# A change to a kernel

A Trainium2 kernel in raw Bass. Each change is traced through the code before it is run; then its result is given, and at the end why.

## The inputs

From the reference program:

~~~python
kernel_name = 'mk_gnn_resnorm_d1_gnn_r8_8d9e11'
_drawn_inputs = setup_inputs
def setup_inputs(seed: int=0):
    np.random.seed(seed)
    _w = jnp.asarray
    def _rec_inputs():
        import jax
        import jax.numpy as jnp
        _gk = jax.random.key(seed)
        x = -0.000202 + 1 * jax.random.normal(jax.random.fold_in(_gk, 1), (6250, 256), jnp.float32)
        src = jax.random.randint(jax.random.fold_in(_gk, 2), (200000,), 0, 6250, jnp.int32)
        dst = jax.random.randint(jax.random.fold_in(_gk, 3), (200000,), 0, 6250, jnp.int32)
        _o = jnp.argsort(dst, stable=True)
        src = src[_o]
        dst = dst[_o]
        return (x, src, dst)
    x, src, dst = _rec_inputs()
    def _L0_gnn_setup():
        import jax, jax.numpy as jnp
        import numpy as np
        N_NODES = 3125
        N_EDGES = 50000
        D = 256
        key = jax.random.key(seed)
        k1, k2, k3, k4, k5 = jax.random.split(key, 5)
        feat = jax.random.normal(k1, (N_NODES, D), dtype=jnp.float32)
        src = jax.random.randint(k2, (N_EDGES,), 0, N_NODES, dtype=jnp.int32)
        dst = jax.random.randint(k3, (N_EDGES,), 0, N_NODES, dtype=jnp.int32)
        a = float(np.sqrt(6.0 / (D + D)))
        W1 = jax.random.uniform(k4, (D, D), minval=-a, maxval=a, dtype=jnp.float32)
        W2 = jax.random.uniform(k5, (D, D), minval=-a, maxval=a, dtype=jnp.float32)
        b = jnp.zeros((D,), dtype=jnp.float32)
        return {'feat': feat, 'W1': W1, 'W2': W2, 'b': b, 'src': src, 'dst': dst}
    _L0_gnn_all = _L0_gnn_setup()
    _L0_gnn_in = {k: v for k, v in _L0_gnn_all.items() if k in ('W1', 'W2', 'b')}
    del _L0_gnn_all
    return {'x': x, 'src': src, 'dst': dst, 'L0_gnn_W1': _L0_gnn_in['W1'], 'L0_gnn_W2': _L0_gnn_in['W2'], 'L0_gnn_b': _L0_gnn_in['b']}
def setup_inputs(seed=0):
    import zlib
    import numpy as np
    out = dict(_drawn_inputs(seed))
    spreads = {'L0_gnn_b': (0.0, 0.8)}
    factors = {'L0_gnn_W2': 5.306}
    for name, (base, spread) in spreads.items():
        noise = np.random.default_rng([zlib.crc32(name.encode()), seed]).standard_normal(out[name].shape)
        drawn = base * np.exp(spread * noise) if base else spread * noise
        out[name] = jnp.asarray(drawn.astype(out[name].dtype))
    for name, factor in factors.items():
        out[name] = (out[name] * factor).astype(out[name].dtype)
    return out
~~~

## The kernel

This version passes the check below. Parts that the changes do not touch are left out, as marked.

~~~python
from contextlib import ExitStack
import concourse.bass as bass
from concourse import mybir
F32 = mybir.dt.float32
BF16 = mybir.dt.bfloat16
I32 = mybir.dt.int32
U16 = mybir.dt.uint16
F16 = mybir.dt.float16
ALU = mybir.AluOpType
ACT = mybir.ActivationFunctionType
AX_X = mybir.AxisListType.X
P = 128
TILES = 8
RING = 4
QUARTERS = 4
W = 48
NEAR = 4
LAG = 2
LEAD = 2
GATHER_BLOCKS = 23
LIST_N = 4
LIST_T = 2
LISTS_W = 2
KEY_RING = 4
EROW = 64
PAD_ID = 8191
PARTS = 3
X_CHUNKS = 7
HT = 16
UNROLL = 20
FIRST_TURNS = 2
HI_RING = 4
STEP_LEAD = 8
SIGN_GROUPS = (4, 9, 14, 19)
HIGH_ON_ACT = (1, 3, 4, 6)
LOW_ON_DVE = ()
SPAN = 7
BATCH = 4
SLOTS = 8
def build(nc, x, src, dst, w1, w2, bias, out):
    N, D = x.shape
    E = src.shape[0]
    H = D // P
    BLOCKS = -(-N // P)
    BG = GATHER_BLOCKS
    BD = BLOCKS - BG
    ROWS_LAST = N - (BLOCKS - 1) * P
    HIST_GROUPS = -(-E // (P * HT * UNROLL)) * UNROLL
    GROUPS = BG * QUARTERS + 1
    TC = -(-HIST_GROUPS * HT // P)
    TT = TC * P
    GT = -(-(GROUPS + 1) // QUARTERS) * QUARTERS * TILES
    FULL_CHUNKS = E // (P * P)
    REST_ROWS, REST_EDGES = divmod(E - FULL_CHUNKS * P * P, P)
    BC = BLOCKS // X_CHUNKS
    WN = LISTS_W * LIST_N
    WT = LISTS_W * LIST_T
    WB = P // WN
    WQ = WB // QUARTERS
    SETS = -(-BD * WB * LISTS_W // P)
    WE = LIST_T * P
    WROWS = WE // EROW
    ND0 = BG * P
    LKEYS = LIST_N * BLOCKS
    KEYS = LISTS_W * LKEYS
    TAB = SETS * P * LIST_T
    assert TAB >= (BD * WB + 2 * WQ) * WT and SETS * LIST_N < P and E % EROW == 0
    ROW_CHUNKS = TC * P // EROW
    SET_N = P * LIST_N
    assert SET_N & (SET_N - 1) == 0
    TAKEN = GROUPS * TILES + SETS * WE + GROUPS
    y_dram = nc.dram_tensor("y_parts", [BLOCKS * P, PARTS * D], BF16, kind="Internal").ap()
    ctx = ExitStack()
    with ctx:
        def sb(name, shape, dt):
            return ctx.enter_context(nc.sbuf_tensor(name, shape, dt))
        def sem(name):
            return ctx.enter_context(nc.semaphore(name))
        ident = sb("ident", [P, P], F32)
        ones = sb("ones", [P, P], F32)
        ones_b = sb("ones_b", [P, 1], BF16)
        iota_f = sb("iota_f", [P, W], F32)
        iota_h = sb("iota_h", [P, LKEYS], F16)
        w1_sb = sb("w1_sb", [P, H, D], F32)
        w2_sb = sb("w2_sb", [P, H, D], F32)
        bias_sb = sb("bias_sb", [P, D], F32)
        idx_tab = sb("idx_tab", [P, GT], U16)
        rel = sb("rel", [P, GT], F16)
        base_i = sb("base_i", [1, GT // TILES], I32)
        key_tab = sb("key_tab", [P, TAB], F16)
        lo_tab = sb("lo_tab", [P, TAB], F16)
        rs = sb("rs", [P, BLOCKS], F32)
        yp_1 = sb("yp_1", [P, BLOCKS, PARTS * D + 2], BF16)
        yp = yp_1[:, :, 0:PARTS * D].rearrange("p b (k d) -> p b k d", k=PARTS)
        general = sb("general", [1, 1], I32)
# ... lines 96 to 110 left out
        with ph1:
            def sb1(name, shape, dt):
                return ph1.enter_context(nc.sbuf_tensor(name, shape, dt))
# ... lines 114 to 141 left out
            WWORDS = 2 * SETS * WE
# ... lines 143 to 145 left out
            free = words[:, 3 * WWORDS:].bitcast(F32)
            in_group = free[:, 0:GROUPS * TILES]
            in_window = free[:, GROUPS * TILES:GROUPS * TILES + SETS * WE]
            half_lo = words[:, -TT:].bitcast(F32)
            lo_step = words[:, -TT - HT * P:-TT].bitcast(BF16).rearrange("p (k t n) -> p k t n", k=2, t=HT)
            taken = free[:, GROUPS * TILES + SETS * WE:].bitcast(BF16)[:, 0:TAKEN]
            in_reach = words[0:1, -TT - HT * P - 3 * P:].bitcast(F32)[:, 0:GROUPS]
            assert GROUPS <= P and 3 * WWORDS + GROUPS * TILES + SETS * WE + TAKEN // 2 + 1 <= (
                BLOCKS * (PARTS * D + 2) // 2 - TT - HT * P - 3 * P)
            differ = words[:, -TT - HT * P - P:-TT - HT * P].bitcast(F32)
# ... lines 156 to 164 left out
            def ps1(name, shape):
                return ph1.enter_context(nc.psum_tensor(name, shape, F32))
# ... lines 167 to 172 left out
            total_ps = base_ps
            batches = [(s, c, min(4, TC - c)) for s in (1, 0) for c in range(0, TC, 4)]
            DST_BATCHES = len(batches) // 2
            assert UNROLL % HI_RING == 0 and (UNROLL - len(SIGN_GROUPS)) % 2 == 0 and len(SIGN_GROUPS) % 2 == 0
            assert SIGN_GROUPS[0] >= STEP_LEAD - HI_RING and all(b >= a + STEP_LEAD for a, b in
                                                                 zip(SIGN_GROUPS, SIGN_GROUPS[2:] + tuple(q + UNROLL for q in SIGN_GROUPS)))
            with nc.Block() as block:
                @block.sync
                def _(sp):
# ... lines 182 to 201 left out
                    for c in range(X_CHUNKS):
                        if c + 1 in LOW_ON_DVE:
                            sp.wait_ge(s_lo_dve, sum(i <= c + 1 for i in LOW_ON_DVE))
                        else:
                            sp.wait_ge(s_lo3, sum(i + 1 not in LOW_ON_DVE for i in range(c + 1)))
                        sp.dma_start(y_dram[c * BC * P:(c + 1) * BC * P, :].rearrange("(c p) d -> p c d", p=P),
                                     yp_1[:, c * BC:(c + 1) * BC, 0:PARTS * D]
# ... lines 209 to 211 left out
                def _(pool):
# ... lines 213 to 221 left out
                    nc.gpsimd.iota(thr_i[:, :], pattern=[[SET_N, SETS]], base=ND0, channel_multiplier=LIST_N)
                    nc.gpsimd.iota(held_i[0:1, :], pattern=[[P, GT // TILES // QUARTERS], [0, QUARTERS]], base=-LAG * P,
                                   channel_multiplier=0)
                    nc.gpsimd.iota(iota_i[:, :], pattern=[[1, LKEYS]], base=0, channel_multiplier=0)
# ... lines 226 to 245 left out
                    GE = GROUPS * TILES
                    m = [0]
                    def link(ins):
                        m[0] += 1
                        ins.then_inc(s_mask, 1)
                        pool.wait_ge(s_mask, m[0])
                    def within(mask, values, low, high):
                        link(nc.gpsimd.tensor_scalar(mask, values, low, high, ALU.max, ALU.min))
                        link(nc.gpsimd.tensor_tensor(mask, mask, values, ALU.subtract))
                        link(nc.gpsimd.tensor_scalar(mask, mask, 0.0, None, ALU.is_equal))
                    pool.wait_ge(s_near1, 1)
                    within(in_reach[:, :], near[0:1, 0:GROUPS], float(P), float(NEAR * P))
                    pool.wait_ge(s_rel, 1)
                    within(in_group[:, :], rel[:, 0:GE], 0.0, float(W - 1))
# ... lines 260 to 267 left out
                    for c in range(X_CHUNKS):
                        if c + 1 not in LOW_ON_DVE:
                            pool.wait_ge(s_mid, c + 1)
                            b = slice(c * BC, (c + 1) * BC)
# ... lines 272 to 274 left out
                def _(dve):
                    n = [0]
                    def link(ins):
                        n[0] += 1
                        ins.then_inc(s_setup, 1)
                        dve.wait_ge(s_setup, n[0])
# ... lines 281 to 301 left out
                    SHARE = ROW_CHUNKS // 2
# ... lines 303 to 319 left out
                    def factor_hots(j, q):
                        g = j * UNROLL + q
                        for k, n, hots in ((1, BLOCKS, hi_hot1), (0, P, lo_hot1)):
                            if k == 0 and q in SIGN_GROUPS:
                                continue
                            dve.wait_ge(s_hist, g + (1 if k == 1 else HI_RING - 1))
                            half = q % HI_RING if k == 1 else sum(i not in SIGN_GROUPS for i in range(q)) % 2
                            last = nc.vector.tensor_tensor(hots[:, half, :, :], iota_x[:, 0:n, :],
                                                           lohi[:, k, bass.ds(g * HT, HT)].unsqueeze(1)
                                                           .to_broadcast([P, n, HT]), ALU.is_equal)
                        last.then_inc(s_hot1, 1)
                    with nc.vector.Fori(0, FIRST_TURNS) as j:
                        for q in range(UNROLL):
                            factor_hots(j, q)
                    nc.vector.tensor_scalar(idx_tab[:, :], srcT[:, 0:GT], float(N - 1), None, ALU.min)
                    dve.wait_ge(s_basep, 1)
                    link(nc.vector.tensor_tensor(near[0:1, :], base_ps[0:1, 0:GT // TILES], held[0:1, :], ALU.subtract))
                    nc.vector.sem_inc(s_near1, 1)
                    nc.vector.tensor_scalar(base_i[0:1, :], near[0:1, :], 0.0, float(NEAR * P), ALU.max, ALU.min)
                    nc.vector.tensor_tensor(rel[:, :].rearrange("p (g t) -> p g t", t=TILES),
                                            dstT[:, 0:GT].rearrange("p (g t) -> p g t", t=TILES),
# ... lines 341 to 345 left out
                    for s in range(SETS):
                        last = nc.vector.tensor_scalar(wkey[:, 0, s, :], wedge[:, 1, s, :], thr[:, s:s + 1],
                                                       float(LIST_N), ALU.subtract, ALU.min)
                    link(last)
                    link(nc.vector.tensor_scalar(wkey[:, 0, :, :], wkey[:, 0, :, :], -1.0, float(BLOCKS),
# ... lines 351 to 358 left out
                    link(nc.vector.reduce_sum(total[0:1, :], total_ps[0:1, :], axis=AX_X))
                    nc.vector.tensor_scalar(general[0:1, :], total[0:1, :], float(E + GROUPS), None,
                                            ALU.not_equal).then_inc(s_flag, 1)
                    dve.wait_ge(s_histall, 1)
# ... lines 363 to 371 left out
                    for c in range(X_CHUNKS):
                        if c not in HIGH_ON_ACT:
                            for b in range(c * BC, (c + 1) * BC):
                                last = nc.vector.tensor_scalar(yp[:, b, 0, :], xs[:, b, :], rs[:, b:b + 1], None,
                                                               ALU.mult)
                            last.then_inc(s_hi, 1)
                            dve.wait_ge(s_hi, sum(i not in HIGH_ON_ACT for i in range(c + 1)))
                        else:
                            dve.wait_ge(s_hi_act, sum(i in HIGH_ON_ACT for i in range(c + 1)))
                        for b in range(c * BC, (c + 1) * BC):
# ... lines 382 to 405 left out
                    def steps(j):
                        for at, q in enumerate(SIGN_GROUPS):
                            g = j * UNROLL + q
                            act.wait_ge(s_hist, g - (STEP_LEAD - HI_RING - 1))
                            for t in range(HT):
                                last = nc.scalar.activation(lo_step[:, at % 2, t, :], iota_b[:, :], ACT.Sign,
                                                            bias=half_lo[:, bass.ds(g * HT + t, 1)])
                            last.then_inc(s_step, 1)
# ... lines 414 to 441 left out
                def _(pe):
                    pe.wait_ge(s_const, 1)
                    for b, (k, c, m) in enumerate(batches):
                        pe.wait_ge(s_edgef if k else s_edgef_src, 1)
                        if b >= 2:
                            pe.wait_ge(s_trc, b - 1)
# ... lines 448 to 465 left out
                    def histogram(j, q):
                        g = j * UNROLL + q
                        pe.wait_ge(s_hot1, g + 1)
                        if q in SIGN_GROUPS:
                            at = SIGN_GROUPS.index(q)
                            pe.wait_ge(s_step, j * len(SIGN_GROUPS) + (at + 1))
                        half = sum(i not in SIGN_GROUPS for i in range(q)) % 2
                        for t in range(HT):
                            if q in SIGN_GROUPS:
                                last = nc.tensor.matmul(step_ps[:, 0:BLOCKS], lo_step[:, at % 2, t, :],
                                                        hi_hot1[:, q % HI_RING, :, t], start=False, stop=False)
                            else:
                                last = nc.tensor.matmul(hist_ps[:, 0:BLOCKS], lo_hot1[:, half, :, t],
                                                        hi_hot1[:, q % HI_RING, :, t], start=False, stop=False)
# ... lines 480 to 500 left out
                    for at in range(0, TAKEN, 512):
                        n = min(512, TAKEN - at)
                        last = nc.tensor.matmul(total_ps[0:1, 0:n], ones_b[:, :], taken[:, at:at + n],
                                                start=(at == 0), stop=(at + n == TAKEN))
# ... lines 505 to 510 left out
        with ph2:
            def sb2(name, shape, dt):
                return ph2.enter_context(nc.sbuf_tensor(name, shape, dt))
            def ps2(name, shape, dt=F32):
                return ph2.enter_context(nc.psum_tensor(name, shape, dt))
# ... lines 516 to 551 left out
            s_grp = sem("s_grp")
            s_acc = sem("s_acc")
            s_spread = sem("s_spread")
            s_lo = sem("s_lo")
# ... lines 556 to 559 left out
            s_gb = sem("s_gb")
            s_near = sem("s_near")
            s_g0 = sem("s_g0")
            def pair(name):
                return [sem(f"{name}0"), sem(f"{name}1")]
# ... lines 565 to 568 left out
            CW = H * W
            STEPS = max(BG, BD - LEAD) + LAG
            LOOP = (LAG + 1, min(BG, BD - LEAD))
            SPLIT = [0] + [BLOCKS * i // (WB - 1) for i in range(WB)]
            def parts_of(j):
                if not isinstance(j, int):
                    return (QUARTERS, True, True, True, True)
                c = j + LEAD
                return (max(0, min(QUARTERS, GROUPS - j * QUARTERS)) if j >= 0 else 0, c < BD, 1 <= c <= BD,
                        LAG <= j < BG + LAG, LAG <= c < BD + LAG)
            def run(engine, step):
                for j in range(-LEAD, LOOP[0]):
                    step(j)
                with engine.Fori(*LOOP) as j:
                    step(j)
                for j in range(LOOP[1], STEPS):
                    step(j)
            def landed(j, q):
                return (j * (QUARTERS // RING) + (q // RING + 1)) * (16 * TILES)
            def turn(j, k):
                n = j - LAG + 1 - LEAD if k == 1 else j - LAG + 2 + LEAD
                return max(1, min(n, (BD, BG)[k] + 1)) if isinstance(j, int) else n
            def block_of(j, k):
                return j - LAG + k * BG
            with nc.Block() as block:
                @block.sync
                def _(sp):
                    def load(j, k):
                        b = block_of(j, k)
                        n = ROWS_LAST if isinstance(b, int) and b == BLOCKS - 1 else P
                        sp.dma_start(xb[0:n, k, :], x[bass.ds(b * P, n), :]).then_inc(s_xb[k], 16)
                    def finish(j, k, more):
                        b = block_of(j, k)
                        n = ROWS_LAST if isinstance(b, int) and b == BLOCKS - 1 else P
                        sp.wait_ge(s_o[k], j - LAG + 1)
                        sp.dma_start(out[bass.ds(b * P, n), :], o_sb[0:n, :]).then_inc(s_out[k], 16)
                        if more:
                            load(j + 1, k)
                        sp.wait_ge(s_out[k], (j - LAG) * 16 + 16)
                        sp.sem_inc(s_stored[k], 1)
                    def step(j):
                        for k in (1, 0):
                            if parts_of(j)[3 + k]:
                                finish(j + k * LEAD, k, not isinstance(j, int) or parts_of(j + 1)[3 + k])
                    def steps():
                        load(LAG, 1)
                        load(LAG, 0)
                        for k in range(2):
                            sp.sem_inc(s_stored[k], 1)
                        for j in range(LAG - LEAD, LAG):
                            step(j)
                        with nc.sync.Fori(LAG, LOOP[1]) as j:
                            step(j)
                        for j in range(LOOP[1], STEPS):
                            step(j)
                    steps()
                @block.gpsimd
                def _(pool):
                    def gathers(j, q):
                        pool.wait_ge(s_idx, j * QUARTERS + (q + 1))
                        nc.gpsimd.nop(nofuse=True)
                        pool.wait_ge(s_grp, j * QUARTERS + (q + 1))
                        nc.gpsimd.nop(nofuse=True)
                        for t in range(TILES):
                            nc.gpsimd.indirect_dma_start(
                                out=y_rows[:, q % RING, t, :], out_offset=None, in_=y_dram[:, :],
                                in_offset=bass.IndirectOffsetOnAxis(ap=idx8[:, q % RING, t:t + 1], axis=0)
                            ).then_inc(s_rows[q % RING], 16)
# ... lines 637 to 642 left out
                    nc.gpsimd.nop(nofuse=True)
                    with nc.gpsimd.Fori(0, GROUPS // QUARTERS) as j:
                        for q in range(QUARTERS):
                            gathers(j, q)
                    for g in range(GROUPS // QUARTERS * QUARTERS, GROUPS):
                        gathers(g // QUARTERS, g % QUARTERS)
                @block.scalar
                def _(act):
                    def copy_idx(j, q):
                        nc.scalar.copy(idx8[:, q % RING, :], idx_tab[:, bass.ds((j * QUARTERS + q) * TILES, TILES)]
                                       ).then_inc(s_idx, 1)
                    def spread(Q):
                        act.wait_ge(s_lo, Q + 1)
                        nc.scalar.copy(spread_lo[:, :, :],
                                       lo_tab[:, bass.ds(Q * (WQ * WT), WQ * WT)].unsqueeze(2)
                                       .to_broadcast([P, WQ * WT, P])).then_inc(s_spread, 1)
                    def keep_counts(j, i):
                        act.wait_ge(s_win, j * WB + (i + 3))
                        if i == 0:
                            act.wait_ge(s_dense, j + 1)
                        at = counts[:, bass.ds(j % 2, 1), :, i * WN:(i + 1) * WN].rearrange("p o s d -> p (o s) d")
                        nc.scalar.copy(at, win_ps[:, i % 2, 0:KEYS].rearrange("p (d s) -> p s d", s=BLOCKS)
                                       ).then_inc(s_cnt, 1)
                    def block_sums(j):
                        act.wait_ge(s_near, j)
                        act.wait_ge(s_g0, j - LAG + 1)
                        nc.scalar.copy(gb[:, :, :], gT[:, bass.ds((j % 2) * H, H), 0:P]).then_inc(s_gb, 1)
                        nc.scalar.copy(cb[0:1, :], cnt[0:1, bass.ds(j % 2, 1), 0:P].rearrange("p o n -> p (o n)")
                                       ).then_inc(s_gb, 1)
                    def copy_uvT(j, k):
                        act.wait_ge(s_uvT[k], j - LAG + 2)
                        act.wait_ge(s_prod[1 - k], turn(j, k))
                        nc.scalar.copy(uvT[:, :, :], uvT_ps[:, :].rearrange("p (h n) -> p h n", n=P)
                                       ).then_inc(s_uvc[k], 1)
                    def row_norm(j, k):
                        act.wait_ge(s_emb[k], j - LAG + 2)
                        nc.scalar.activation(ysum[:, k, :], emb[:, k, :], ACT.Square, accum_out=ss[:, k:k + 1]
                                             ).then_inc(s_sq[k], 1)
                        act.wait_ge(s_sq[k], j - LAG + 1)
                        nc.scalar.activation(nrm[:, k:k + 1], ss[:, k:k + 1], ACT.Sqrt).then_inc(s_norm[k], 1)
                    def row_std(j, k):
                        act.wait_ge(s_var[k], j - LAG + 1)
                        nc.scalar.activation(std[:, k:k + 1], veps[:, k:k + 1], ACT.Sqrt).then_inc(s_std[k], 1)
                    def step(j):
                        groups, windows, _, end0, end1 = parts_of(j)
                        c = j + LEAD
                        more = not isinstance(j, int) or c + 1 < BD
                        for q in range(QUARTERS):
                            for i in range(WQ):
                                if (q, i) == (2, 0) and end1:
# ... lines 693 to 705 left out
                                if (q, i) == (1, 2) and end0:
                                    copy_uvT(j, 0)
                                if i == 1 and windows and (q < QUARTERS - 1 or more):
                                    spread(c * QUARTERS + (q + 2))
                            if not isinstance(j, int) or 0 <= j and j * QUARTERS + q + RING < GROUPS:
                                act.wait_ge(s_rows[q % RING], landed(j, q))
                                copy_idx(j, q + RING)
# ... lines 713 to 718 left out
                def _(pe):
                    def group(j, q):
                        g = j * QUARTERS + q
                        pe.wait_ge(s_rows[q % RING], landed(j, q))
                        pe.wait_ge(s_hot, g + 1)
                        pe.wait_ge(s_acc, g + 1)
                        for h in range(H):
                            for t in range(TILES):
# ... lines 727 to 735 left out
                    def window(j, i):
                        if i % WQ == 0:
                            pe.wait_ge(s_lo, j * QUARTERS + (i // WQ + 2))
                        pe.wait_ge(s_key, j * WB + (i + 1))
                        pe.wait_ge(s_cnt, j * WB + (i + 1))
                        for t in range(WT):
                            at = t // LIST_T * LKEYS
                            last = nc.tensor.matmul(win_ps[:, i % 2, at:at + LKEYS],
                                                    lo_hot[:, (i // WQ) % 2, (i % WQ) * WT + t, :],
                                                    key_hot[:, i % KEY_RING, t, :],
                                                    start=(t % LIST_T == 0), stop=(t % LIST_T == LIST_T - 1))
                        last.then_inc(s_win, 1)
                    def product(j, i):
                        if i == 1:
                            if isinstance(j, int) and j == 1:
                                pe.wait_ge(s_zero, 1)
                            pe.wait_ge(s_cnt, j * WB + 2)
                            pe.wait_ge(s_uv[1], j)
                        for s in range(SPLIT[i], SPLIT[i + 1]):
                            lhsT = counts[:, bass.ds((j + 1) % 2, 1), s, :].rearrange("p o d -> p (o d)")
                            for m in range(PARTS) if s > 0 else reversed(range(PARTS)):
                                n = D + 1 if m == PARTS - 1 else D
                                last = nc.tensor.matmul(g_ps[:, 1, 0:n], lhsT, yp_1[:, s, m * D:m * D + n],
                                                        start=(s == 0 and m == PARTS - 1),
                                                        stop=(s == BLOCKS - 1 and m == PARTS - 1))
                        if i == WB - 1:
                            last.then_inc(s_dense, 1)
                    def turn_sums(j):
                        pe.wait_ge(s_gb, 2 * (j - LAG) + 2)
                        pe.wait_ge(s_uv[0], j - LAG + 1)
                        for h in range(H):
                            nc.tensor.transpose(g_ps[:, 0, h * P:(h + 1) * P], gb[:, h, :], ident[:, :])
                        nc.tensor.matmul(g_ps[:, 0, D:D + 1], cb[0:1, :], ones_b[0:1, 0:1],
                                         start=True, stop=True).then_inc(s_g0, 1)
                    def turn_uv(j, k):
                        pe.wait_ge(s_uv[k], j - LAG + 2)
                        pe.wait_ge(s_uvc[1 - k], turn(j, k))
                        for i in range(2):
                            for h in range(H):
                                last = nc.tensor.transpose(uvT_ps[:, (i * H + h) * P:(i * H + h + 1) * P],
                                                           uv[:, i, h * P:(h + 1) * P], ident[:, :])
                        last.then_inc(s_uvT[k], 1)
                    def weights(j, k):
                        pe.wait_ge(s_uvc[k], j - LAG + 2)
                        pe.wait_ge(s_emb[1 - k], turn(j, k))
                        for i, w in enumerate((w1_sb, w2_sb)):
                            for h in range(H):
                                last = nc.tensor.matmul(emb_ps[:, 0:D], uvT[:, i * H + h, :], w[:, h, :],
                                                        start=(i == 0 and h == 0), stop=(i == 1 and h == H - 1))
                        last.then_inc(s_prod[k], 1)
                    def step(j):
                        groups, windows, products, end0, end1 = parts_of(j)
                        c = j + LEAD
                        for q in range(QUARTERS):
                            if q < groups:
                                group(j, q)
                            for i in range(q * WQ, (q + 1) * WQ):
                                if windows:
                                    window(c, i)
                                if products:
                                    product(c, i)
                                if i == WQ - 1 and end0:
                                    turn_sums(j)
                                if i == 2 and end1:
                                    turn_uv(c, 1)
                                if i == WQ and end1:
                                    weights(c, 1)
                                if i == WQ + 1 and end0:
                                    turn_uv(j, 0)
                                if i == 2 * WQ - 1 and end0:
                                    weights(j, 0)
                    nc.tensor.sem_inc(s_grp, RING)
                    nc.tensor.sem_inc(s_win, 2)
                    nc.tensor.sem_inc(s_dense, 2)
                    nc.tensor.sem_inc(s_g0, 1)
                    for k in range(2):
                        nc.tensor.sem_inc(s_uvT[k], 1)
                        nc.tensor.sem_inc(s_prod[k], 1)
                    run(nc.tensor, step)
                @block.vector
                def _(dve):
                    def one_hots(j, q):
                        g = j * QUARTERS + q
                        dve.wait_ge(s_grp, g + (RING - 1))
                        nc.vector.tensor_tensor(hot[:, q % 2, :, :],
                                                iota_f[:, 0:W].unsqueeze(1).to_broadcast([P, TILES, W]),
                                                rel[:, bass.ds(g * TILES, TILES)].unsqueeze(2).to_broadcast([P, TILES, W]),
                                                ALU.is_equal).then_inc(s_hot, 1)
                    def accumulate(j, g, half):
                        if isinstance(g, int) and g == 0:
                            dve.wait_ge(s_zero, 1)
                        base = nc.vector.value_load(base_i[0:1, bass.ds(g, 1)], min_val=0, max_val=NEAR * P)
                        dve.wait_ge(s_grp, g + (RING + 1))
                        at = gT[:, bass.ds((j % 2) * H, H), bass.ds(base, W)]
                        nc.vector.tensor_tensor(at, at, grp_ps[:, half, 0:CW].rearrange("p (h w) -> p h w", h=H), ALU.add)
                        at = cnt[0:1, bass.ds(j % 2, 1), bass.ds(base, W)].rearrange("p o w -> p (o w)")
                        nc.vector.tensor_tensor(at, at, grp_ps[0:1, half, CW:CW + W], ALU.add).then_inc(s_acc, 1)
                        dve.wait_ge(s_acc, g + 3)
                    def move_on(j):
                        if not isinstance(j, int) or j > LAG:
                            dve.wait_ge(s_gb, 2 * (j - LAG))
                        keep = (NEAR - 1) * P + W
                        new, old = bass.ds((j % 2) * H, H), bass.ds(((j + 1) % 2) * H, H)
                        nc.vector.tensor_copy(gT[:, new, 0:keep], gT[:, old, P:P + keep])
                        nc.vector.tensor_copy(gT[:, new, keep:], zeros[:, :, :])
                        new, old = bass.ds(j % 2, 1), bass.ds((j + 1) % 2, 1)
                        nc.vector.tensor_copy(cnt[0:1, new, 0:keep], cnt[0:1, old, P:P + keep])
                        nc.vector.tensor_copy(cnt[0:1, new, keep:], zeros[0:1, 0:1, :]).then_inc(s_near, 1)
                        dve.wait_ge(s_near, j)
                    def place_hots(Q, half):
                        dve.wait_ge(s_spread, Q + 1)
                        if not isinstance(Q, int) or Q > 1:
                            dve.wait_ge(s_win, Q * WQ - (WQ - 2))
                        nc.vector.tensor_tensor(lo_hot[:, half, :, :],
                                                iota_h[:, 0:P].unsqueeze(1).to_broadcast([P, WQ * WT, P]),
                                                spread_lo[:, :, :], ALU.is_equal).then_inc(s_lo, 1)
                    def key_hots(j, i):
                        if not isinstance(j, int) or j * WB + i >= KEY_RING:
                            dve.wait_ge(s_win, j * WB + (i + 3 - KEY_RING))
                        for t in range(WT):
                            last = nc.vector.tensor_scalar(key_hot[:, i % KEY_RING, t, :], iota_h[:, :],
                                                           key_tab[:, bass.ds((j * WB + i) * WT + t, 1)], None,
                                                           ALU.is_equal)
                        last.then_inc(s_key, 1)
                    def sums(j, k):
                        b = block_of(j, k)
                        if k == 0:
                            dve.wait_ge(s_g0, j - LAG + 2)
                        else:
                            dve.wait_ge(s_dense, j + 1)
                        dve.wait_ge(s_xb[k], (j - LAG) * 16 + 16)
                        dve.wait_ge(s_uvT[1 - k], turn(j, k))
                        nc.vector.tensor_scalar(has[:, k:k + 1], g_ps[:, k, D:D + 1], 0.0, None, ALU.is_gt)
                        nc.vector.scalar_tensor_tensor(out=uv[:, 0, :], in0=g_ps[:, k, 0:D],
                                                       scalar=rs[:, bass.ds(b, 1)], in1=xb[:, k, :],
                                                       op0=ALU.mult, op1=ALU.add)
                        nc.vector.scalar_tensor_tensor(out=uv[:, 1, :], in0=g_ps[:, k, 0:D],
                                                       scalar=rs[:, bass.ds(b, 1)], in1=xb[:, k, :],
                                                       op0=ALU.mult, op1=ALU.mult).then_inc(s_uv[k], 1)
                    LINKS = 8
                    def link(ins, j, k, at):
                        ins.then_inc(s_v[k], 1)
                        dve.wait_ge(s_v[k], (j - LAG) * LINKS + at)
                    def embed(j, k):
                        dve.wait_ge(s_prod[k], j - LAG + 2)
                        link(nc.vector.scalar_tensor_tensor(out=emb[:, k, :], in0=emb_ps[:, 0:D], scalar=has[:, k:k + 1],
                                                            in1=bias_sb[:, :], op0=ALU.mult, op1=ALU.add), j, k, 1)
                        nc.vector.scalar_tensor_tensor(out=emb[:, k, :], in0=emb[:, k, :], scalar=0.01,
                                                       in1=emb[:, k, :], op0=ALU.mult, op1=ALU.max).then_inc(s_emb[k], 1)
                    def residual(j, k):
                        dve.wait_ge(s_norm[k], j - LAG + 1)
                        link(nc.vector.tensor_scalar(nrm[:, k:k + 1], nrm[:, k:k + 1], 1e-12, None, ALU.max), j, k, 2)
                        link(nc.vector.reciprocal(inv[:, k:k + 1], nrm[:, k:k + 1]), j, k, 3)
                        link(nc.vector.scalar_tensor_tensor(out=ysum[:, k, :], in0=emb[:, k, :], scalar=inv[:, k:k + 1],
                                                            in1=xb[:, k, :], op0=ALU.mult, op1=ALU.add), j, k, 4)
                        link(nc.vector.bn_stats(stats[:, k, :], ysum[:, k, :]), j, k, 5)
                        nc.vector.nop(nofuse=True)
                        link(nc.vector.bn_aggr(mv[:, k, :], stats[:, k, :]), j, k, 6)
                        nc.vector.tensor_scalar(veps[:, k:k + 1], mv[:, k, 1:2], 1e-5, None, ALU.add).then_inc(s_var[k], 1)
                    def layer_norm(j, k):
                        dve.wait_ge(s_std[k], j - LAG + 1)
                        link(nc.vector.reciprocal(rstd[:, k:k + 1], std[:, k:k + 1]), j, k, 7)
                        dve.wait_ge(s_stored[1 - k], turn(j, k))
                        nc.vector.tensor_scalar(o_sb[:, :], ysum[:, k, :], mv[:, k, 0:1], rstd[:, k:k + 1],
                                                ALU.subtract, ALU.mult).then_inc(s_o[k], 1)
                        nc.vector.sem_inc(s_v[k], 1)
                    def step(j):
                        groups, windows, _, end0, end1 = parts_of(j)
                        c = j + LEAD
                        for q in range(QUARTERS):
                            i = q * WQ
                            if windows:
                                key_hots(c, i)
                            if q < groups:
                                one_hots(j, q + 1)
                            if q == 1 and end0:
                                sums(j, 0)
                            if windows:
                                key_hots(c, i + 1)
                            if q == 0 and end1:
                                sums(c, 1)
                            if q == 3 and end1:
                                layer_norm(c, 1)
                            if q == 3 and end0:
                                residual(j, 0)
                            if windows:
                                key_hots(c, i + 2)
                            if windows and (q < QUARTERS - 1 or not isinstance(j, int) or c + 1 < BD):
                                place_hots(c * QUARTERS + (q + 1), (q + 1) % 2)
                            if not isinstance(j, int) or 0 < j * QUARTERS + q <= GROUPS:
                                accumulate(j - 1 if q == 0 else j, j * QUARTERS + q - 1, (q + 1) % 2)
                            if q == 0 and (not isinstance(j, int) or j > 0):
                                move_on(j)
                            if q == 2 and end1:
                                residual(c, 1)
                            if q == 2 and end0:
                                embed(j, 0)
                            if windows:
                                key_hots(c, i + 3)
                            if q == 1 and end1:
                                embed(c, 1)
                            if q == 3 and end0:
                                layer_norm(j, 0)
                    nc.vector.sem_inc(s_acc, 2)
                    nc.vector.sem_inc(s_lo, 1)
                    nc.vector.sem_inc(s_cnt, 2)
                    for k in range(2):
                        nc.vector.sem_inc(s_uv[k], 1)
                        nc.vector.sem_inc(s_uvc[k], 1)
                        nc.vector.sem_inc(s_emb[k], 1)
                    one_hots(0, 0)
                    place_hots(0, 0)
                    run(nc.vector, step)
        ph3 = ExitStack()
        with ph3:
            def sb3(name, shape, dt):
                return ph3.enter_context(nc.sbuf_tensor(name, shape, dt))
            def ps3(name, shape):
                return ph3.enter_context(nc.psum_tensor(name, shape, F32))
            PASSES = BLOCKS // SPAN
            NODES = SPAN * P
            LISTS = next(n for n in range(P, 0, -1) if E % n == 0 and E // n % (SLOTS * BATCH) == 0)
            EDGES = E // LISTS
            TURNS = EDGES // (SLOTS * BATCH)
            BATCHES = TURNS * SLOTS
            LINKS3 = 8
            assert PASSES * SPAN == BLOCKS
            p_src = sb3("p_src", [P, EDGES], I32)
            p_dsti = sb3("p_dsti", [P, EDGES], I32)
            p_dst = sb3("p_dst", [P, EDGES], F32)
            p_iotai = sb3("p_iotai", [P, NODES], I32)
            p_iota = sb3("p_iota", [P, NODES], F16)
            p_zeros = sb3("p_zeros", [P, D + 1], BF16)
            p_rownum = sb3("p_rownum", [P, SLOTS, BATCH], I32)
            p_rows = sb3("p_rows", [P, SLOTS, BATCH, PARTS * D], BF16)
            p_hot = sb3("p_hot", [P, 2, BATCH, NODES], F16)
            p_x = sb3("p_x", [P, D], F32)
            p_has = sb3("p_has", [P, 1], F32)
            p_uv = sb3("p_uv", [P, 2, D], F32)
            p_uvT = sb3("p_uvT", [P, 2 * H, P], F32)
            p_emb = sb3("p_emb", [P, D], F32)
            p_y = sb3("p_y", [P, D], F32)
            p_out = sb3("p_out", [P, D], F32)
            p_ss = sb3("p_ss", [P, 1], F32)
            p_norm = sb3("p_norm", [P, 1], F32)
            p_inv = sb3("p_inv", [P, 1], F32)
            p_stats = sb3("p_stats", [P, 6], F32)
            p_mv = sb3("p_mv", [P, 2], F32)
            p_veps = sb3("p_veps", [P, 1], F32)
            p_std = sb3("p_std", [P, 1], F32)
            p_rstd = sb3("p_rstd", [P, 1], F32)
            sum_ps = ps3("sum_ps", [P, SPAN, 512])
            turn_ps = ps3("turn_ps", [P, 512])
            q_pad = sem("q_pad"); q_edges = sem("q_edges"); q_iota = sem("q_iota"); q_setup = sem("q_setup")
            q_zeros = sem("q_zeros")
            q_num = sem("q_num")
            q_rows = [sem(f"q_rows{b}") for b in range(SLOTS)]
            q_hot = sem("q_hot")
            q_batch = sem("q_batch")
            q_move = sem("q_move")
            q_sums = sem("q_sums")
            q_x = sem("q_x"); q_uv = sem("q_uv"); q_turned = sem("q_turned"); q_uvT = sem("q_uvT")
            q_prod = sem("q_prod"); q_emb = sem("q_emb"); q_sq = sem("q_sq"); q_norm = sem("q_norm")
            q_v = sem("q_v"); q_var = sem("q_var"); q_std = sem("q_std"); q_out = sem("q_out")
            q_done = sem("q_done"); q_stored = sem("q_stored")
            def run_passes(engine, one_pass):
                with engine.Fori(0, PASSES - 1) as p:
                    one_pass(p)
                one_pass(PASSES - 1)
            def run_batches(engine, p, batch):
                with engine.Fori(0, TURNS) as t:
                    for b in range(SLOTS):
                        batch(p * TURNS + t, (p * TURNS + t) * SLOTS + b, b, t)
            def rows_of(p, i):
                return ROWS_LAST if isinstance(p, int) and p * SPAN + i == BLOCKS - 1 else P
            def when_general(engine):
                flag = engine.value_load(general[0:1, 0:1], min_val=0, max_val=1)
                return engine.If(flag > 0)
# ... lines 1014 to 1021 left out
                        def stores(p):
                            for i in range(SPAN):
                                at = p * (SPAN * P) + i * P
                                n = rows_of(p, i)
                                sp.dma_start(p_x[0:n, :], x[bass.ds(at, n), :]).then_inc(q_x, 16)
                                sp.wait_ge(q_out, p * SPAN + (i + 1))
                                sp.dma_start(out[bass.ds(at, n), :], p_out[0:n, :]).then_inc(q_done, 16)
                                sp.wait_ge(q_done, (p * SPAN + (i + 1)) * 16)
                                sp.sem_inc(q_stored, 1)
# ... lines 1031 to 1041 left out
                        def gathers(turn, n, slot, t):
                            pool.wait_ge(q_num, n + 1)
                            nc.gpsimd.nop(nofuse=True)
                            pool.wait_ge(q_batch, n + 1)
                            nc.gpsimd.nop(nofuse=True)
                            for k in range(BATCH):
                                nc.gpsimd.indirect_dma_start(
                                    out=p_rows[:, slot, k, :], out_offset=None, in_=y_dram[:, :],
                                    in_offset=bass.IndirectOffsetOnAxis(ap=p_rownum[:, slot, k:k + 1], axis=0)
                                ).then_inc(q_rows[slot], 16)
# ... lines 1052 to 1056 left out
                        def numbers(turn, n, slot, t):
                            act.wait_ge(q_batch, n + 1)
                            nc.scalar.copy(p_rownum[:, slot, :],
                                           p_src[:, bass.ds(t * (SLOTS * BATCH) + slot * BATCH, BATCH)]
                                           ).then_inc(q_num, 1)
# ... lines 1062 to 1079 left out
                        def batch(turn, n, slot, t):
                            pe.wait_ge(q_rows[slot], turn * (16 * BATCH) + 16 * BATCH)
                            pe.wait_ge(q_hot, n + 1)
                            for k in range(BATCH):
                                for i in range(SPAN):
                                    lhsT = p_hot[:, slot % 2, k, i * P:(i + 1) * P]
                                    for m in range(PARTS):
                                        nc.tensor.matmul(sum_ps[:, i, 0:D], lhsT, p_rows[:, slot, k, m * D:(m + 1) * D],
                                                         start=False, stop=False, skip_group_check=True)
                                    last = nc.tensor.matmul(sum_ps[:, i, D:D + 1], lhsT, ones_b[:, :],
                                                            start=False, stop=False, skip_group_check=True)
                            last.then_inc(q_batch, 1)
# ... lines 1092 to 1121 left out
                        def one_hots(turn, n, slot, t):
                            dve.wait_ge(q_batch, n + (SLOTS - 1))
                            for k in range(BATCH):
                                last = nc.vector.tensor_scalar(
                                    p_hot[:, slot % 2, k, :], p_iota[:, :],
                                    p_dst[:, bass.ds(t * (SLOTS * BATCH) + (slot * BATCH + k), 1)], None, ALU.is_equal)
                            last.then_inc(q_hot, 1)
                        def link(ins, n, at):
                            ins.then_inc(q_v, 1)
                            dve.wait_ge(q_v, n * LINKS3 + at)
# ... lines 1132 to 1178 left out
_INS = ['x', 'src', 'dst', 'L0_gnn_W1', 'L0_gnn_W2', 'L0_gnn_b']
def kernel(**inputs):
# ... lines 1181 to 1186 left out
    for name in _INS:
        a = _np.ascontiguousarray(inputs[name])
        arrays[f"in_{name}_dram"] = a
        args.append(nc.dram_tensor(f"in_{name}_dram", a.shape, _mybir.dt.from_np(a.dtype), kind="ExternalInput").ap())
    shape = tuple(inputs['x'].shape)
    args.append(nc.dram_tensor("out_0_dram", shape, _mybir.dt.float32, kind="ExternalOutput").ap())
# ... lines 1193 to 1196 left out
~~~

## The check

Each version is built for the chip and then run in the instruction-level simulator with its race detector on. The run must end, and the outputs must be finite and agree with the reference within bounds. A version can fail by a data race, a semaphore race, a deadlock, NaN or inf, wrong values, a read of memory that it has not written, or a refusal by the build. The simulator fills memory that was never written with NaN and refuses most reads of bytes that still belong to an earlier tile.

## Change 1, to the kernel above

~~~diff
--- before.py
+++ after.py
@@ -16,8 +16,8 @@
 W = 48
 NEAR = 4
 LAG = 2
-LEAD = 2
-GATHER_BLOCKS = 23
+LEAD = 3
+GATHER_BLOCKS = 22
 LIST_N = 4
 LIST_T = 2
 LISTS_W = 2
~~~

### Trace

1. The diff has one hunk. `LEAD` goes from 2 to 3: it touches `c = j + LEAD`, `turn`, `STEPS`, `LOOP`, and the prologue starts of `run` and of the sync queue. `GATHER_BLOCKS` goes from 23 to 22: it touches `BG`, `BD`, `GROUPS`, `GT`, `TAKEN`, `ND0`, the table widths and every phase-2 trip count.

2. Sizes. BLOCKS = 49, BG = 22, BD = 27, GROUPS = 89, WN = 8, WT = 4, WB = 16, WQ = 4. SETS = ceil(27·32/128) = 7, unchanged. TAB = 7·128·2 = 1792, and the assert needs (27·16 + 8)·4 = 1760, so it holds. GT = 92·8 = 736 (768 before); TAKEN = 712 + 1792 + 89 = 2593 (2629 before). Buffers shrink or stay, so no space sum is needed.

3. Table indices. `key_hots(26, 15)` reads column 431·4 + 3 = 1727. The last `spread` is c = 26, q = 2: Q = 108, columns 1728 to 1743, inside 1792. `one_hots(22, 1)` reads `rel` columns 712 to 719, inside 736. All are in bounds.

4. Step range. `STEPS = max(BG, BD - LEAD) + LAG` = max(22, 24) + 2 = 26. `LOOP` = (3, 22). Steps run j = -3..2 unrolled, 3..21 in the loop, 22..25 unrolled. At j = 21 there are 89 - 84 = 5 groups left, so four full quarters; c = 24 is below 27. The loop body is valid throughout. `end1` needs c = 2..28, so j = -1..25. `end0` needs `LAG <= j < BG + LAG`, so j = 2..23.

5. Do the alternation counts still match LEAD = 3? For k = 1 at c = 6 (j = 3), `turn` gives 6 - 2 + 1 - 3 = 2: the seed plus k = 0's block at j = 2. For k = 0 at j = 2, `turn` gives 2 - 2 + 2 + 3 = 5: the seed plus c = 2, 3, 4, 5. Both name the immediately preceding user of the shared buffer. The unrolled tail clamps to BG + 1 = 23 and BD + 1 = 28, which are the final counts. The alternation holds.

6. The sync queue starts at `range(LAG - LEAD, LAG)` = -1, 0, 1, so c = 2 is first. Its loop is 2..21; the last loop load is c = 25, block 45. Block 48 (c = 28) is reached with an integer index, so 106 rows are used. That part is sound.

7. Does the gather side end cleanly, now that BG + LAG = 24 is two short of STEPS = 26? The last `accumulate` is g = 88 at j = 22, q = 1, and it has its group. However `step` on the vector engine also has `if q == 0 and (not isinstance(j, int) or j > 0): move_on(j)`, with no upper bound. `move_on` waits `dve.wait_ge(s_gb, 2 * (j - LAG))`.

8. `s_gb` rises by two in each `block_sums`. The matching consumer, `turn_sums`, runs only under `end0`: j = 2..23, 22 times. If `block_sums` is gated the same way, `s_gb` ends at 44. At j = 24 the wait is 44 and is met. At j = 25 the wait is 46 and is never met. Old values: `end0` covered j = 2..24, giving 46, and j = 25 waited for exactly 46, so the old tail had no slack.

9. The call site of `block_sums` lies in the left-out part of the scalar `step`. Would an ungated call rescue it? `block_sums(24)` waits `s_g0` >= 23; the seed 1 plus 22 `turn_sums` is 23, so it would run and lift `s_gb` to 46. If ungated, `block_sums(25)` would then wait `s_g0` >= 24, which never arrives, and the scalar queue would stop instead. An `end0` gate or a call in every tail step therefore ends in a stall; a gate admitting j = 24 but not 25 is the only escape, and nothing printed suggests one.

10. Consequence on the vector queue at j = 25: `move_on` comes at q = 0, before `layer_norm(28, 1)` at q = 3. That result would raise `s_o[1]` for block 48, so sync waits in `finish(28, 1)` too. The Trainium skill's page on debugging hangs gives an unsatisfiable semaphore wait as a usual kernel-level cause.

11. Other places: the window, product and `counts` indices shown all run on c, so the odd LEAD does not break their parity. `gT` and `cnt` use j alone. No earlier race appears in the printed lines.

12. Weighing: the shortfall of two in `s_gb` is independent of schedule, and comes from STEPS exceeding BG + LAG by two. The forecast is a hang in the final phase-2 step, with the unseen gate of `block_sums` as the remaining doubt.

Verdict before the run: it deadlocks (chance of passing: 5 in 100).

### Result

The version deadlocked.

~~~text
DeadlockException: Deadlock detected!
simulate(): machine quiescent with 13 timeline(s) still parked — deadlock:
  The program has branches, so an instruction said to be still to come may never run.
  Core 0: DVE is stuck at I-10386 (TensorCopy, kernel.py:839): s_gb (Sem161) is 44 and must be >= 46. Everything found on this core that adds to it has run; ACT I-4228 (TensorCopy, kernel.py:670) is the last in program order.
  Core 0: PE is stuck at I-10422 (EventSemaphore, just before kernel.py:1012): barrier_Pool_Activation_PE_DVE_SP_release (Sem97) is 0 and must be >= 1. PL I-10429 (EventSemaphore, just before kernel.py:1012) would add 4, but c
~~~

## Trying a fix

Steps 7 and 8 found this fault: DVE in `move_on` finds `s_gb` at 44 where 46 is needed, the wait of j = 25. All found additions have run. The repair can end `move_on` with its last reader, at j = BG + LAG - 1 = 23.

~~~diff
--- before.py
+++ after.py
@@ -925,5 +925,5 @@
                             if not isinstance(j, int) or 0 < j * QUARTERS + q <= GROUPS:
                                 accumulate(j - 1 if q == 0 else j, j * QUARTERS + q - 1, (q + 1) % 2)
-                            if q == 0 and (not isinstance(j, int) or j > 0):
+                            if q == 0 and (not isinstance(j, int) or 0 < j < BG + LAG):
                                 move_on(j)
                             if q == 2 and end1:
~~~

The last `accumulate` is at j = 22, and the last sums taken from `gT` and `cnt` likely belong to j = 23, so `move_on` at 24 and 25 serves nothing. The vector queue can then finish `embed(28, 1)`, `residual` and `layer_norm`; `s_stored[0]` reaches its clamped 23. The risk is a left-out wait on `s_near` above 23, or a wrong value or race that the stall hid. Neither looks likely. Chance of passing: 88 in 100.

The patched version failed with a data race.

~~~text
RaceCondition: Single-core race (core 0)
WRITE(o_sb) without proper synchronization with prior op READ(o_sb) that updates s_out1 to 416, but this WRITE only waited on s_out1 >= 400. The prior op is SDMA packets on HWDGE queue of SP (qSPDynamicHW) engines 0,1,2,3,4,5,6,7,8,9,10,11,12,13,14,15 (#113 on engine 0).
Prior Instruction I-3346 :  SP DMACopy wait:S[s_o1]>=26 out=[dt.float32@out_0_dram_set+1540096:[[256, 128], [1, 256]]] in=[dt.float32@o_sb_set:[[256, 128], [1, 256]]] queue=qSPDynamicHW mode=Copy oob_is_err=True cce_op=AluOpType.bypass single_packet=False ant_dge_precooked=True  update:S[s_out1]+=16
[cut]
~~~

### A second try, on top of the first

The stall is gone and a race that it hid shows. The message, cut after the prior instruction, names the store of `o_sb` that lifts `s_out1` to 416, the 26th: c = 27, at j = 24. The write is `layer_norm(28, 1)` at j = 25. `end0` stops at j = 23, so two k = 1 blocks follow each other, while `dve.wait_ge(s_stored[1 - k], turn(j, k))` asks only for 23 stores of k = 0. The same pairing at the start is covered by the next full load, queued behind the store on the same rings. Block 48 loads 106 rows, which spread over 2 engines, leaving the other rings unordered; its issue proves only count 400. The write needs the preceding same-k store. `turn` serves other semaphores, so a second wait in `layer_norm` fits best.

~~~diff
--- before.py
+++ after.py
@@ -897,4 +897,5 @@
                         link(nc.vector.reciprocal(rstd[:, k:k + 1], std[:, k:k + 1]), j, k, 7)
                         dve.wait_ge(s_stored[1 - k], turn(j, k))
+                        dve.wait_ge(s_stored[k], j - LAG + 1)
                         nc.vector.tensor_scalar(o_sb[:, :], ysum[:, k, :], mv[:, k, 0:1], rstd[:, k:k + 1],
                                                 ALU.subtract, ALU.mult).then_inc(s_o[k], 1)
~~~

For c = 28 the new count is 27: the seed and the stores of c = 2 to 27, each confirmed through `s_out`. At c = 2 and j = 2 the seed meets it. The next increment needs this block's `s_o`, so it is ordered after the wait and no deadlock or semaphore race arises. `uv`, `uvT` and `emb_ps` of c = 27 are finished before `sums(28, 1)` by the vector queue's chain. A left-out line is the remaining doubt. Chance of passing: 90 in 100.

The patched version passed the check.

The run confirms both mends together; the patched version was not run on a chip. The new wait cures the race. Only c = 28 needs it; at c = 3 to 5 it asks for full completion where ring order sufficed. Nothing of the change is given up. The second cause's "only for 23 stores of k = 0" is off: 23 is the seed plus 22 stores. No further place shows.

## Why change 1 failed

A wait above the total of all increments is never met; this follows from the code's arithmetic. A chip would hang as well, as the Trainium skill's page on debugging hangs says of unsatisfiable semaphore waits. With 23 gather blocks the starting kernel's `s_gb` ended at 46, exactly what j = 25 asked for. `move_on` now ends at j = 23, where its wait is 42.

The second fault has its own rule: a buffer shared by two streams may be rewritten only after its actual last reader is done, and a count of the other stream proves that only while the streams alternate. Before the change, `layer_norm(27, 1)` at j = 25 waited for `s_stored[0]` of 24: the seed plus 23 stores, the last of them at j = 24. The sync queue confirms c = 26 before that store, so `o_sb` was covered. With `LEAD = 3` and 22 gather blocks, c = 27 and c = 28 have no k = 0 block between them.

The trace in hindsight. Steps 7 and 8 decided the first fault, and their counts hold, the old one without slack included. Steps 8 and 9 rested on the left-out call of `block_sums`; the first message shows that no call lifted `s_gb` for j = 24 or 25, so step 9's scalar stall is not what happened.

Step 5 missed the second fault. Its "The unrolled tail clamps to BG + 1 = 23 and BD + 1 = 28, which are the final counts" is right as a count, but "The alternation holds" is not: for c = 28 the preceding user of `o_sb` is c = 27, of the same k. Step 6 noted the 106 rows of block 48 and called that part sound, without asking what that short load leaves unordered. The stall came earlier in the vector queue and hid the race.

To carry over. When a change moves work between two interleaved streams of unequal length, compare each stream's last trip with the shared step count. For a call not bounded to its own stream, compare its last wait with the total of increments that stream gives. Where one stream runs on alone, check that each shared buffer's writer is also ordered after its own stream's previous reader.
